# A change to a kernel

A Trainium2 kernel in Tile. Each change is traced through the code before it is run; then its result is given, and at the end why.

## The inputs

From the reference program:

~~~python
kernel_name = 'mk_gnn_preln_d1_gnn_r8_49c34e'
_drawn_inputs = setup_inputs
def setup_inputs(seed: int=0):
    np.random.seed(seed)
    _w = jnp.asarray
    def _rec_inputs():
        import jax
        import jax.numpy as jnp
        _gk = jax.random.key(seed)
        x = -0.000202 + 1 * jax.random.normal(jax.random.fold_in(_gk, 1), (12500, 128), jnp.float32)
        _s = jax.random.randint(jax.random.fold_in(_gk, 2), (200000,), 0, 12500, jnp.int32)
        _d = jax.random.randint(jax.random.fold_in(_gk, 3), (200000,), 0, 12500, jnp.int32)
        _loop = jnp.arange(12500, dtype=jnp.int32)
        src = jnp.concatenate([_s, _d, _loop])
        dst = jnp.concatenate([_d, _s, _loop])
        _o = jnp.argsort(dst, stable=True)
        src = src[_o]
        dst = dst[_o]
        edge_attr_64 = 0.000155561 + 1.00019 * jax.random.normal(jax.random.fold_in(_gk, 11), (412500, 64), jnp.float32)
        return (x, src, dst, edge_attr_64)
    x, src, dst, edge_attr_64 = _rec_inputs()
    def _L0_gnn_setup():
        import jax, jax.numpy as jnp
        import numpy as np
        N_NODES, N_EDGES = (6250, 75000)
        NODE_DIM, EDGE_DIM = (128, 64)
        H, HD = (4, 32)
        key = jax.random.key(seed)
        k = jax.random.split(key, 6)
        node_features = jax.random.normal(k[0], (N_NODES, NODE_DIM), jnp.float32)
        edge_indices = jax.random.randint(k[1], (2, N_EDGES), 0, N_NODES, jnp.int32)
        edge_features = jax.random.normal(k[2], (N_EDGES, EDGE_DIM), jnp.float32)
        W_node = jax.random.normal(k[3], (H * HD, NODE_DIM), jnp.float32) / np.sqrt(NODE_DIM).astype(np.float32)
        W_edge = jax.random.normal(k[4], (H * HD, EDGE_DIM), jnp.float32) / np.sqrt(EDGE_DIM).astype(np.float32)
        a = jax.random.normal(k[5], (H, 3 * HD), jnp.float32)
        return {'node_features': node_features, 'edge_indices': edge_indices, 'edge_features': edge_features, 'W_node': W_node, 'W_edge': W_edge, 'a': a}
    _L0_gnn_all = _L0_gnn_setup()
    _L0_gnn_in = {k: v for k, v in _L0_gnn_all.items() if k in ('W_node', 'W_edge', 'a')}
    del _L0_gnn_all
    return {'x': x, 'src': src, 'dst': dst, 'edge_attr_64': edge_attr_64, 'L0_gnn_W_node': _L0_gnn_in['W_node'], 'L0_gnn_W_edge': _L0_gnn_in['W_edge'], 'L0_gnn_a': _L0_gnn_in['a']}
def setup_inputs(seed=0):
    import zlib
    import numpy as np
    out = dict(_drawn_inputs(seed))
    spreads = {}
    factors = {}
    for name, (base, spread) in spreads.items():
        noise = np.random.default_rng([zlib.crc32(name.encode()), seed]).standard_normal(out[name].shape)
        drawn = base * np.exp(spread * noise) if base else spread * noise
        out[name] = jnp.asarray(drawn.astype(out[name].dtype))
    for name, factor in factors.items():
        out[name] = (out[name] * factor).astype(out[name].dtype)
    return out
~~~

## The kernel

This version passes the check below. Parts that the changes do not touch are left out, as marked.

~~~python
from contextlib import ExitStack
import concourse.bass as bass
import concourse.tile as tile
from concourse import mybir
from concourse.bass import ds
from concourse.masks import make_identity
from concourse._compat import with_exitstack
F32 = mybir.dt.float32
# ... lines 9 to 14 stand in the diff
ENG = mybir.EngineType
P = 128
N = 12500
D = 128
E = 412500
K = 64
H = 4
HD = D // H
T = 7
CE = T * P
CT = 2 * T
NCH = -(-E // CE)
LAST = -(-(E - (NCH - 1) * CE) // P)
SB = 4
CB = 2 * SB - 1
NBT = -(-NCH // CB)
ALONE = 4
NSC = -(-(NCH + CB) // 2)
NC2 = NSC * 2
HALF = 4 * P
MB = 2
MC = MB * CB
W = 32
RING = 3
AHEAD = 4
EARLY = 4
NB = -(-N // P)
NQ = NB * (P // W)
GB = 7
XB = 9
LOOSE = 1
RAW = (T * CB, 2 * XB)
XS = 3
R = 2 * SB * H
NQT = P // R
AW = HD + 3
# ... lines 51 to 57 stand in the diff
ROWSEMS = 8
WIDE = ROW * 4
NODE = H * 4
LEVELS = 5
RINGS = 8192
RL = 32
SPROWS = 112
FRONT = 64
ACTROWS = 112
MIDDLE = 16
WHILE = 32
# ... lines 69 to 74 stand in the diff
    return min(P, E - c * CE - t * P)
def chunk_of(b):
    return min(b * CB, NCH)
def by_row(b):
    return (1 if b % EVERY == 0 or b == LOOSE + 1 else 2) if LOOSE < b < NBT else 0
def act_rows(b):
    return 0 if b <= LOOSE + 1 else MIDDLE if b == NBT - 1 else ACTROWS
def merges():
    pairs = [(b, b + MB - 1) for b in range(0, NBT - ALONE, MB)]
    return pairs + [(b, b) for b in range(len(pairs) * MB, NBT)]
def merge_of(b):
# ... lines 86 to 91 stand in the diff
        last = (b0 + n) * P + 2 * W
        b = next((b for _, b in merges() if chunk_of(b + 1) * CE * N >= last * E), NBT - 1)
        got.append((b0, n, b if b0 + n < NB else NBT - 1))
        b0 += n
    return got
# ... lines 97 to 101 left out
def kernel_body(
    ctx: ExitStack,
    tc: tile.TileContext,
# ... lines 105 to 110 stand in the diff
    w_edge: bass.AP,
    a_col: bass.AP,
    out: bass.AP,
):
    nc = tc.nc
    NG = -(-NC2 // P)
    const = ctx.enter_context(tc.tile_pool(name="const", bufs=1))
# ... lines 118 to 124 left out
    ident = const.tile([P, P], F32, name="ident")
# ... lines 126 to 131 left out
    eps = const.tile([P, 1], F32, name="eps")
    nc.gpsimd.memset(eps, EPS)
    rcol = const.tile([P, 1], F32, name="rcol")
# ... lines 135 to 154 stand in the diff
    nc.gpsimd.memset(logits, 0.0)
    pen_sb = const.tile([R, CE + 1], F32, name="pen_sb")
    nc.gpsimd.memset(pen_sb, 0.0)
    total = const.tile([1, 1], I32, name="total")
# ... lines 159 to 163 left out
    carry_m = const.tile([P, 1], F32, name="carry_m")
# ... lines 165 to 175 left out
    opening = ctx.enter_context(tc.tile_pool(name="ring0", bufs=1))
    second = ctx.enter_context(tc.tile_pool(name="ring1", bufs=1))
# ... lines 178 to 181 left out
    with (
        tc.manual_schedule(),
        tc.tile_pool(name="prep3", bufs=2) as p3,
        tc.tile_pool(name="prep1", bufs=1) as p1,
        tc.tile_pool(name="prep2", bufs=2) as p2,
        tc.tile_pool(name="prep_ps1", bufs=1, space=bass.MemoryType.PSUM) as pp1,
        tc.tile_pool(name="prep_ps", bufs=2, space=bass.MemoryType.PSUM) as pps,
    ):
        early = [index(b) for b in range(2)]
        raw = [opening.tile([P, T * CB, ROW], F32, name="hs"), second.tile([P, T * CB, ROW], F32, name="hs")]
        for k, n in enumerate(RAW):
            for i in range(n):
                nc.gpsimd.indirect_dma_start(
# ... lines 195 to 200 stand in the diff
        for s in range(2):
            nc.scalar.dma_start(we[:, s, :], w_edge)
        ac = p1.tile([P, 3], F32, name="ac")
        nc.scalar.dma_start(ac, a_col)
        first = p1.tile([P, 1], F32, name="first")
# ... lines 206 to 211 left out
        prf = p1.tile([P, 2], F32, name="prf")
        nc.vector.tensor_copy(prf, pr)
        nc.vector.tensor_copy(rcol, prf[:, 0:1])
        nc.vector.tensor_scalar(tsel, riota[:, 0:P // W], prf[:, 1:2], None, op0=OP.is_equal)
# ... lines 216 to 223 stand in the diff
            for g in range(NG):
                n = min(P, NC2 - g * P)
                dch = p3.tile([P, XB, D], F32, name="xg", bufs=5).rearrange("p b d -> p (b d)")[:, :CE].bitcast(I32)
# ... lines 227 to 293 left out
        def normalize(u):
            s = u.s
            u.hn = p2.tile([P, XS, D], F32, name="hn", bufs=3)
            for i in range(u.m):
# ... lines 298 to 301 left out
                else:
                    nc.scalar.activation(u.hn[:, i, :], s.x[:, k, :].rearrange("p b d -> p (b d)"), AF.Identity,
                                         scale=s.rstd[:, k], bias=s.shift[:, k])
        def turn(u):
            pt = pps.tile([P, XS, P], F32, name="pt")
            for i in range(u.m):
# ... lines 308 to 314 stand in the diff
            for i in range(u.m):
                nc.tensor.matmul(u.ph[:, i, :], u.hT[:, i, :], wall, start=True, stop=True)
# ... lines 317 to 332 left out
            turned = p1.tile([NB, P, H], F32, name="turned")
# ... lines 334 to 344 left out
        for _ in range(5):
# ... lines 346 to 362 left out
        pa = pp1.tile([P, 2 * H], F32, name="pw")
# ... lines 364 to 373 left out
        def chunk_ranges():
# ... lines 375 to 385 left out
            low, top = lines()
            nc.vector.tensor_copy(low, pb[0])
            nc.vector.tensor_tensor_scan(top, low, low, 0.0, op0=OP.max, op1=OP.max)
            off, bi = lines()
            bi = bi.bitcast(I32)
            nc.vector.tensor_tensor(off, low, top, op=OP.is_lt)
# ... lines 392 to 398 stand in the diff
                                    float(NODE), None, op0=OP.mult)
            yield
            bl, qn = lines()
            bl = bl.bitcast(I32)
# ... lines 403 to 408 stand in the diff
            nc.vector.tensor_scalar(bl, bi, W - 1, None, op0=OP.bitwise_and)
            nc.vector.tensor_copy(last, bl)
            nc.vector.tensor_scalar(later, last, rcol, None, op0=OP.is_gt)
# ... lines 412 to 423 left out
        done = ahead - 2
        full = None
# ... lines 426 to 460 left out
        for _ in ranges:
            pass
    stack = ctx.enter_context(ExitStack())
    work = stack.enter_context(tc.tile_pool(name="work", bufs=1))
    rings = [opening, second, stack.enter_context(tc.tile_pool(name="ring2", bufs=1))]
    ps = stack.enter_context(tc.tile_pool(name="ps", bufs=1, space=bass.MemoryType.PSUM))
    bank = ps.tile([P, T * R + W + GB * 4 + MC * 2 + (LEVELS - 1) * T * CB], F32, name="exr")
    ex_ps = bank[:, :T * R].rearrange("p (t r) -> p t r", t=T)
    rows_ps = bank[:, T * R:T * R + W]
    em_ps = bank[:, T * R + W:T * R + W + GB * 4]
# ... lines 471 to 476 stand in the diff
    odd = work.tile([P, CB * T], I32, name="odd")
    pick = work.tile([P, T, CB, W * H // 2], F32, name="pick")
    class Batch:
        pass
    def load(s):
        c0 = s.c0
        s.eft = work.tile([P, SB, CE], F32, name="eft")
        nc.sync.dma_start(s.eft, ef[c0 * K:c0 * K + SB * P, :].rearrange("(j p) e -> p j e", p=P))
    def load_near(s):
        _, at = nc.values_load_multi_w_load_instructions(
            least_b[0:1, s.b, :s.chunks], engines=[ENG.SP], min_val=0, max_val=(NB * P - W) * NODE,
            skip_runtime_bounds_check_because="a dst is at most N, and N + W at most NB * P")
# ... lines 489 to 498 left out
            s.pick = rings[NBT % RING].tile([P, T * CB, ROW], F32, name="hs").rearrange("p i c -> p (i c)")[
                :, :T * CB * n].rearrange("p (t q k) -> p t q k", t=T, q=CB)
        nc.scalar.copy(s.pick[:, :, :s.chunks, :], lw[:, None, :s.chunks, :n].to_broadcast([P, T, s.chunks, n]))
    def choose(s):
# ... lines 503 to 508 left out
        for k in range(LEVELS):
# ... lines 510 to 513 left out
            else:
                more = lw[:, None, :s.chunks, n:].to_broadcast([P, T, s.chunks, n])
            nc.vector.copy_predicated(s.pick[:, :, :s.chunks, :n], bit[:, :, :, None].to_broadcast([P, T, s.chunks, n]), more)
    def open_rows(s):
        if s.hs is not None:
            return
        s.hs = raw[s.b] if s.b < 2 else rings[s.b % RING].tile([P, T * CB, ROW], F32, name="hs")
        s.left = P * by_row(s.b)
        s.by_act = act_rows(s.b)
    def clear_rows(s):
        s.tiles = []
        for t in range(T):
# ... lines 526 to 532 stand in the diff
            hold = nc.gpsimd.memset(gate, 0.0)
            tc.add_manual_dep(hold.ins, behind.ins.name,
                              mybir.DependencyInfo(mybir.DependencyClass.Sync, mybir.DependencyReason.DATA))
# ... lines 536 to 544 left out
    def by_itself(load, group, sems, done, k):
# ... lines 546 to 548 left out
        tc.no_tile_sem_insts.add(load.ins.name)
    def row_by_row(s, engine, kind, n):
        last = s.left
        s.left = max(0, last - n)
        some = last - s.left
        while last > s.left:
            first = max(s.left, last - RL, (last - 1) // P * P)
            _, at = nc.values_load_multi_w_load_instructions(
                row_at[s.b - 2:s.b - 1, first:last], engines=[kind], min_val=0, max_val=(NB * P - 1) * WIDE,
                skip_runtime_bounds_check_because="a src is below N, and N at most NB * P")
# ... lines 559 to 562 left out
            last = first
        return n - some
    def act_some(b, n):
        if b < NBT:
# ... lines 567 to 572 stand in the diff
        tc.declare_fence(wait.ins, group=group)
    def load_pen(s):
        s.pen = pen_sb
        rows = pens[s.c0:s.c0 + CB, :]
# ... lines 577 to 580 left out
    def on_half(s, step):
        tc.declare_no_dep(step.ins, group=f"z{s.b + 1}", reason="the next batch has the other 32 partitions")
        tc.add_manual_dep(step.ins, s.made.ins.name, mybir.DependencyInfo(mybir.DependencyClass.Sync, mybir.DependencyReason.DATA))
    def begin(s):
        s.z = z_ps[s.b % 2 * R:(s.b % 2 + 1) * R, :]
        for part in (slice(0, HALF), slice(HALF, CE)):
# ... lines 587 to 590 left out
    def mark(s):
# ... lines 592 to 596 left out
        dst = s.ends[:, :, 1, :]
        nc.vector.tensor_scalar(dk.rearrange("p (q t) -> p q t", t=T), dst, W - 1, None, op0=OP.bitwise_and)
        key = work.tile([P, CB * T], F32, name="key")
        nc.vector.tensor_scalar(key, away, float(W), float(W), op0=OP.is_ge, op1=OP.mult)
        nc.vector.tensor_tensor(key, key, dk, op=OP.add)
        for q0 in range(0, s.chunks, 2):
            n = min(2, s.chunks - q0)
            k = key[:, q0 * T:(q0 + n) * T].rearrange("p (q t) -> p q t", t=T)
            nc.vector.tensor_tensor(s.hot[:, :, q0:q0 + n, :].rearrange("p t q r -> p q t r"),
                                    rows_ps[:, None, None, :].to_broadcast([P, n, T, W]),
# ... lines 607 to 614 stand in the diff
        open_weights(s)
        weigh_part(s, 0, EARLY if s.b == NBT - 1 else T, before)
    def open_weights(s):
        s.zst = work.tile([P, T, R], F32, name="zst")
        s.att = work.tile([P, BUF], F32, name="a")[:R, :CE]
        s.up = ps.tile([P, BANKS * 512], F32, name="up")[:R, :CE]
        s.m = work.tile([P, BUF], F32, name="m")[:R, :CE]
        s.both = work.tile([P, 2, T, R], F32, name="both")
    def weigh_part(s, t0, t1, before):
        zst, att, up, m, both = s.zst, s.att, s.up, s.m, s.both
# ... lines 625 to 654 left out
    def end_in_parts(s):
        nc.vector.memset(s.pen[:, EARLY * P:EARLY * P + 1], -BIG)
        spans = ((0, EARLY), (EARLY, T))
# ... lines 658 to 662 left out
        sums = []
        def keep(i):
            nc.scalar.copy(r[:, :, 1 + i::len(spans)], sums[i])
        for i, (t0, t1) in enumerate(spans):
            if i:
                landed(nc.vector, "late", late_sems, late_done, 0, s.hs[:, EARLY * CB:, :], s.ends[:, :, :, :])
                weigh_part(s, t0, t1, None)
            else:
# ... lines 671 to 677 stand in the diff
                if held[q] <= t0:
                    nc.vector.memset(sums[i][:, :, q], 0.0)
# ... lines 680 to 689 left out
    def add_up(s, pa, q, t0, t1):
        for t in range(t0, t1):
            for h in range(H):
                scattered[s.b] = nc.tensor.matmul(
                    pa[h * W:(h + 1) * W, q * AW:(q + 1) * AW], s.hot[:, t, q, :],
# ... lines 695 to 701 stand in the diff
            add_up(s, pa, q, 0, T)
    merged, scattered = {}, {}
    def collect(s):
        first, last = merge_of(s.b)
        if s.b == first:
            n = chunks_of(first, last)
            r = work.tile([P, AW * (MC + 1)], F32, name="r")
# ... lines 709 to 718 stand in the diff
        step = n // count
        breaks = new[:, c0:c0 + n] if breaks is None else breaks.rearrange("p c k -> p (c k)")
        flat = (AW - 1) * (n + 1)
        ended = c0 + count == NCH
        up = ps.tile([P, BANKS * 512], F32, name="up")
# ... lines 724 to 739 left out
        scale = up[:, 512:512 + MC]
# ... lines 741 to 746 left out
        part = r[:, :HD + 1, 1:n + 1]
        nc.vector.tensor_tensor(part, part, scale[:, None, :n].to_broadcast([P, HD + 1, n]), op=OP.mult)
        val = work.tile([P, CE], F32, name="up")[:, :flat].rearrange("p (d c) -> p d c", d=AW - 1)
# ... lines 750 to 754 left out
        put = up[:, :MC * 2 * AW].rearrange("p (c j d) -> p c j d", c=MC, j=2)
        nc.vector.tensor_tensor(put[:, :count, :, AW - 1], here,
                                run[:, step:n + 1:step, None].to_broadcast([P, count, 2]), op=OP.mult)
        for k in range(2):
            nc.vector.tensor_tensor(put[:, :count, k, :AW - 1], val[:, :, step:n + 1:step].rearrange("p d c -> p c d"),
                                    here[:, :, k:k + 1].to_broadcast([P, count, AW - 1]), op=OP.mult)
        for i0 in range(0, count, CB):
# ... lines 762 to 769 stand in the diff
        nc.sync.dma_start(dch[:n, :], dstc[g * P:g * P + n, :])
        return dch[:n, :]
    def highest(g, dch):
        n = min(P, NC2 - g * P)
        nc.vector.memset(ext[:, g, 1:2], 0.0)
        nc.vector.tensor_reduce(ext[:n, g, 1:2], dch, AX.X, OP.max)
    def count_windows():
        far = work.tile([P, NG], I32, name="far")
        nc.vector.tensor_tensor(far, ext[:, :, 1], ext[:, :, 0], op=OP.subtract)
# ... lines 779 to 785 stand in the diff
        return row
# ... lines 787 to 794 stand in the diff
        nc.vector.memset(need, 0.0)
        for b0, n, b in parts():
            c = chunk_of(b + 1)
            if c < NCH:
                nc.vector.memset(need[:, c:c + 1], float((b0 + n) * (P // W)))
# ... lines 800 to 807 stand in the diff
        if xg is None:
            xg = pool.tile([P, GB, D], F32, name="xg")
        nc.sync.dma_start(xg[:, :full, :], x[b0 * P:(b0 + full) * P, :].rearrange("(b p) d -> p b d", p=P))
        if full < n:
# ... lines 812 to 833 stand in the diff
        for h in range(H):
            for s in range(4):
                nc.tensor.matmul(po[s * W:(s + 1) * W, h // 2, h % 2, :n, :],
                                 ident[:, h * W:(h + 1) * W], w4[:, :n, s, :], start=True, stop=True,
                                 tile_position=(0, s * W))
        for k in range(2):
            cols = xg[:, :n, k * 2 * HD:(k + 1) * 2 * HD].rearrange("p b (h d) -> p h b d", d=HD)
            nc.vector.tensor_tensor(cols, po[:, k, :, :n, :], cols, op=OP.add)
        def store():
            nc.sync.dma_start(out[b0 * P:(b0 + full) * P, :].rearrange("(b p) d -> p b d", p=P), xg[:, :full, :])
            if full < n:
                nc.scalar.dma_start(out[(b0 + full) * P:N, :], xg[:left, full, :])
        return store
# ... lines 847 to 861 left out
    def rows_late(s):
        n = RAW[1]
        nc.vector.reciprocal(s.rstd, s.rstd)
# ... lines 865 to 875 stand in the diff
                        nc.vector.tensor_scalar(hn[:, i, :], s.x[:, k, :].rearrange("p b d -> p (b d)"),
                                                s.rstd[:, k], shift[:, k], op0=OP.mult, op1=OP.add)
                    else:
                        nc.scalar.activation(hn[:, i, :], s.x[:, k, :].rearrange("p b d -> p (b d)"), AF.Identity,
                                             scale=s.rstd[:, k], bias=shift[:, k])
# ... lines 881 to 887 stand in the diff
                for i in range(XS):
                    nc.tensor.matmul(ph[:, i, :], turned[u - 1][:, i * P:(i + 1) * P], wall, start=True, stop=True)
                rows = s.hs[:, (u - 1) * XS:u * XS, :]
                nc.scalar.copy(rows, ph)
                nc.vector.memset(rows[:, :, :EROW].rearrange("p b (h k) -> p b h k", h=H)[:, :, :, HD:HD + 2], 1.0)
    batches = {}
    def batch(b):
        if b not in batches:
            s = batches[b] = Batch()
            s.b = b
            s.hs = None
            s.c0 = chunk_of(b)
            s.chunks = chunk_of(b + 1) - s.c0
        return batches[b]
    stores = []
    def close(s, coming=NBT):
        first, last = merge_of(s.b)
        if s.b != last:
            return
        merge(chunk_of(first), chunks_of(first, last), *merged.pop(first))
        if any(behind == last for _, _, behind in parts()):
# ... lines 909 to 915 stand in the diff
        load_near(batch(0))
        batch(0).hs = raw[0]
# ... lines 918 to 930 left out
        for b in range(NBT - 1):
# ... lines 932 to 951 left out
            if b:
                more = max(SPROWS - front, batch(b + 1).left)
                more = row_by_row(batch(b + 1), nc.sync, ENG.SP, more)
                if 2 < b < NBT - 2:
                    row_by_row(batch(b + 2), nc.sync, ENG.SP, min(more, max(0, batch(b + 2).left - act_rows(b + 2))))
            if b == NBT - 2:
                spread(batch(b + 1))
                choose(batch(b + 1))
# ... lines 960 to 973 stand in the diff
                spread(batch(b + 1))
            act_some(b + 2, MIDDLE)
# ... lines 976 to 980 left out
            if dch is not None:
                highest(b - 2, dch)
            if b == NBT - 3:
                mark(batch(b + 1))
# ... lines 985 to 993 stand in the diff
                        held_x[b0] = load_part(work, b0, n)
                collect(s)
                close(s)
            if b + 2 < NBT:
# ... lines 998 to 1000 left out
        for store in stores:
            store()
        stores.clear()
        kept = rings[(NBT - 2) % RING].tile([P, T * CB, ROW], F32, name="hs").rearrange("p i c -> p (i c)")[
            :, :GB * D].rearrange("p (b d) -> p b d", d=D)
        for b0, n, behind in parts():
# ... lines 1007 to 1012 left out
    work = stack.enter_context(tc.tile_pool(name="rest", bufs=1))
    ps = stack.enter_context(tc.tile_pool(name="rest_ps", bufs=1, space=bass.MemoryType.PSUM))
    def window():
# ... lines 1016 to 1027 left out
        for s in range(P // W):
            ptn = ps.tile([P, NB], F32, name="pz")
            for h in range(H):
                nc.tensor.matmul(ptn[h * W:(h + 1) * W, :], ident[s * W:(s + 1) * W, s * W:(s + 1) * W],
# ... lines 1032 to 1037 stand in the diff
        nc.vector.tensor_reduce(first, hit, AX.X, OP.max)
# ... lines 1039 to 1044 stand in the diff
            nc.vector.tensor_reduce(got[:, i:i + 1], hit, AX.X, OP.add)
        nc.vector.tensor_tensor(left_row, left_row, sel, op=OP.subtract)
        start = work.tile([1, 2], F32, name="start")
        nc.vector.scalar_tensor_tensor(start, got[:, 0:1].to_broadcast([1, 2]), float(W), got[:, 1:3],
                                       op0=OP.mult, op1=OP.add)
        none = work.tile([1, 1], F32, name="none")
        nc.vector.tensor_scalar(none, first, 0.0, 1e6, op0=OP.is_equal, op1=OP.mult)
# ... lines 1052 to 1055 left out
        low = work.tile([1, 2], F32, name="low")
# ... lines 1057 to 1070 left out
        hs = work.tile([P, CT, ROW], F32, name="hs")
# ... lines 1072 to 1076 left out
        pst = ps.tile([P, 2], F32, name="pz")
# ... lines 1078 to 1084 left out
        nc.vector.tensor_scalar(far, rel, float(W), float(W), op0=OP.is_ge, op1=OP.mult)
        nc.vector.tensor_scalar(rel, rel, 0.0, float(W), op0=OP.is_lt, op1=OP.mult)
# ... lines 1087 to 1105 left out
        nc.scalar.activation(pen, hot, AF.Identity, scale=BIG, bias=neg_big)
        pz = ps.tile([P, CE], F32, name="pz2")
        for part in (slice(0, HALF), slice(HALF, CE)):
# ... lines 1109 to 1111 left out
        pzt = ps.tile([P, T, W], F32, name="pz")
# ... lines 1113 to 1128 left out
        for c in range(2):
            g = work.tile([P, T, H, W], F32, name="g")
            t = slice(c * T, (c + 1) * T)
            nc.vector.tensor_tensor(g, pen[:, t, None, :].to_broadcast([P, T, H, W]),
                                    z[:, t, :, None].to_broadcast([P, T, H, W]), op=OP.add)
            pg = ps.tile([P, T * P], F32, name="pg")
            for i in range(T):
                nc.tensor.transpose(pg[:, i * P:(i + 1) * P], g[:, i, :, :].rearrange("p h r -> p (h r)"), ident)
# ... lines 1137 to 1143 stand in the diff
            nc.vector.tensor_copy(tm[:, 0, :], tt)
            nc.vector.tensor_tensor(tm[:, 1, :], mm, u, op=OP.max)
            nc.vector.tensor_tensor(fade[:, c, :], mm, tm[:, 1, :], op=OP.subtract)
            nc.vector.tensor_copy(mm, tm[:, 1, :])
# ... lines 1148 to 1171 left out
        pa = ps.tile([P, 2, H * AW], F32, name="pa")
        pas = work.tile([P, 2, H * AW], F32, name="pas")
        t2 = ps.tile([P, 2, AW], F32, name="pt")
        for c in range(2):
# ... lines 1176 to 1178 left out
            for i in range(T):
                k = i % 4
                nc.tensor.matmul(pa[k * W:(k + 1) * W, c, :], hot[:, c * T + i, :],
                                 hs[:, c * T + i, :EROW],
                                 start=(i < 4), stop=(i + 4 >= T), tile_position=(0, k * W))
        nc.scalar.copy(pas, pa)
        for h in range(H):
# ... lines 1186 to 1198 stand in the diff
        nc.vector.tensor_scalar(done, rest, 0.0, None, op0=OP.is_le)
        rounds = nc.values_load(done[0:1, 0:1], min_val=0, max_val=1)
        with tc.For_i(0, rounds, 1):
# ... lines 1202 to 1208 stand in the diff
    with tc.For_i(0, windows, 1):
        window()
    for store in stores:
        store()
def kernel(x, src, dst, edge_attr_64, L0_gnn_W_node, L0_gnn_W_edge, L0_gnn_a):
# ... lines 1214 to 1216 left out
    def padded(v, fill):
        full = np.full((NC2 * CE,) + v.shape[1:], fill, v.dtype)
# ... lines 1219 to 1222 left out
    f = padded(np.asarray(edge_attr_64), 0).reshape(NC2, CE, K).transpose(0, 2, 1)
    arrays = {
        "x": np.ascontiguousarray(x),
        "ends": np.ascontiguousarray(
# ... lines 1227 to 1232 stand in the diff
        "w_edge": np.ascontiguousarray(L0_gnn_W_edge),
        "a_col": np.ascontiguousarray(
            np.asarray(L0_gnn_a).reshape(H, 3, HD).transpose(0, 2, 1)).reshape(D, 3),
    }
    nc = bacc.Bacc("TRN2", target_bir_lowering=False, num_devices=1, dynamic_dma_scratch_size=RINGS)
    args = [nc.dram_tensor(f"in_{k}", v.shape, mybir.dt.from_np(v.dtype), kind="ExternalInput").ap()
            for k, v in arrays.items()]
    args.append(nc.dram_tensor("out_0", (N, D), F32, kind="ExternalOutput").ap())
# ... lines 1241 to 1244 left out
~~~

## The check

Each version is built for the chip and then run in the instruction-level simulator with its race detector on. The run must end, and the outputs must be finite and agree with the reference within bounds. A version can fail by a data race, a semaphore race, a deadlock, NaN or inf, wrong values, a read of memory that it has not written, or a refusal by the build. The simulator fills memory that was never written with NaN and refuses most reads of bytes that still belong to an earlier tile. Tile gives a tile its slot at its first write; tiles of one tag take their slots in the order in which the code first writes them, while other ready work may be reordered; a deadlock over slots is found when the kernel is built.

## Change 1, to the kernel above

~~~diff
--- before.py
+++ after.py
@@ -9,6 +9,7 @@
 BF16 = mybir.dt.bfloat16
 I32 = mybir.dt.int32
 U8 = mybir.dt.uint8
+U16 = mybir.dt.uint16
 AF = mybir.ActivationFunctionType
 OP = mybir.AluOpType
 AX = mybir.AxisListType
@@ -51,7 +52,7 @@
 HB = HD + 1
 EROW = H * AW
 ROW = EROW + H
-RUN = 512
+RUN = 256
 BUF = max(CE, MC * 2 * AW, CB * H * AW)
 BANKS = 2
 BIG = 2.0**100
@@ -69,6 +70,10 @@
 EVERY = 4
 HEADROWS = 32
 EPS = 1e-5
+PT = 2
+PQ = 2
+COLS = NB * P
+WQ = 50
 def tiles_of(c):
     return 0 if c >= NCH else T if c < NCH - 1 else LAST
 def rows_of(c, t):
@@ -86,6 +91,10 @@
     return next((i, j) for i, j in merges() if i <= b <= j)
 def chunks_of(first, last):
     return chunk_of(last + 1) - chunk_of(first)
+def picked(b):
+    return range(PQ, PQ + PT) if LOOSE < b < NBT else range(0)
+def base_of(b):
+    return sum(4 * n for _, n, behind in parts() if behind < b)
 def parts():
     got, b0 = [], 0
     for n in [GB] * (NB // GB - 1) + [GB - GB // 2, GB // 2]:
@@ -105,6 +114,7 @@
     x: bass.AP,
     ends: bass.AP,
     lone: bass.AP,
+    kept: bass.AP,
     dstc: bass.AP,
     ef: bass.AP,
     w_node: bass.AP,
@@ -135,20 +145,25 @@
     pid_c = const.tile([P, 1], I32, name="pid_c")
     nc.gpsimd.iota(pid_c, pattern=[[0, 1]], base=0, channel_multiplier=1)
     floor = const.tile([P, NC2], F32, name="floor")
-    acc = const.tile([P, NQ, AW], F32, name="acc")
+    bulk = const.tile([P, COLS + WQ * AW], F32, name="bulk")
+    feats = bulk[:, :COLS]
+    acc = bulk[:, COLS:].rearrange("p (q d) -> p q d", d=AW)
     spared = [0]
     def spare(n):
         spared[0] += n
-        return acc.rearrange("p q d -> p (q d)")[:, spared[0] - n:spared[0]]
-    lastm = const.tile([P, NC2, 2], F32, name="lastm")
+        return bulk[:, COLS + spared[0] - n:COLS + spared[0]]
+    wall = const.tile([P, ROW], F32, name="wall")
+    cols = const.tile([P, PT * P], U16, name="cols")
+    fresh = const.tile([P, 1], I32, name="fresh")
+    lastm = const.tile([P, NC2, 2], U8, name="lastm")
     new = const.tile([P, NC2], F32, name="new")
     shared = const.tile([P, NC2], I32, name="shared")
     q0 = shared[0:1, :]
+    q_rel = shared[W:W + 1, :]
     row_at = shared[P // 2:P // 2 + NBT - 2, :2 * P]
     least_b = const.tile([1, NBT, CB + 1], I32, name="least_b")
     wa3 = const.tile([P, SB, R], F32, name="wa3")
     ext = const.tile([P, NG, 2], F32, name="ext")
-    base = const.tile([1, NC2], F32, name="base")
     bad = const.tile([1, NC2], F32, name="bad")
     left_row = bad[:, :NSC]
     logits = const.tile([P, T, R], F32, name="logits")
@@ -195,6 +210,8 @@
                     out=raw[k][:, i, :D], out_offset=None, in_=x[:, :],
                     in_offset=bass.IndirectOffsetOnAxis(ap=early[k][:, i % CB, 0, i // CB:i // CB + 1], axis=0))
         nc.scalar.dma_start(row_at, lone)
+        cols_i = p1.tile([P, PT * P], I32, name="cols_i")
+        nc.scalar.dma_start(cols_i[P // 2:P // 2 + NBT - 2, :], kept)
         wn = p1.tile([P, D], F32, name="wn")
         nc.scalar.dma_start(wn, w_node)
         we = p1.tile([P, 2, K], F32, name="we")
@@ -216,8 +233,8 @@
         nc.vector.tensor_scalar(rsame, riota, rcol, None, op0=OP.is_equal)
         nc.vector.memset(ext, 0.0)
         nc.vector.memset(wa3, 0.0)
-        wall = spare(ROW)
         nc.vector.memset(wall, 0.0)
+        nc.vector.memset(fresh, 1)
         tn = p1.tile([P, NB, H], F32, name="tn")
         loaded = []
         def load_extents():
@@ -308,7 +325,11 @@
                 nc.tensor.transpose(pt[:, i, :], u.hn[:, i, :], ident)
             u.pt = pt
         def keep_turned(u):
-            u.hT = p2.tile([P, XS, P], F32, name="hT", bufs=3)
+            if u.s.raw:
+                u.hT = p2.tile([P, XS, P], F32, name="hT", bufs=3)
+            else:
+                at = (u.s.b0 + u.i0) * P
+                u.hT = feats[:, at:at + u.m * P].rearrange("p (i n) -> p i n", n=P)
             nc.vector.tensor_scalar(u.hT[:, :u.m, :], u.pt[:, :u.m, :], 0.0, None, op0=OP.max)
         def project(u):
             u.ph = pps.tile([P, XS, ROW], F32, name="ph")
@@ -392,7 +413,6 @@
             nc.vector.scalar_tensor_tensor(off, pb[1], 0.0, off, op0=OP.is_lt, op1=OP.max)
             yield
             nc.vector.tensor_copy(bad, off[0:1, :])
-            nc.vector.scalar_tensor_tensor(base, bad, -float(W), low[0:1, :], op0=OP.mult, op1=OP.add)
             nc.vector.scalar_tensor_tensor(floor, off, -1e6, low, op0=OP.mult, op1=OP.add)
             nc.vector.tensor_copy(bi, top)
             nc.vector.tensor_scalar(least_b[:, :, :CB], bi[0:1, :NBT * CB].rearrange("o (b c) -> o b c", c=CB),
@@ -403,6 +423,7 @@
             nc.vector.tensor_scalar(bl, bi, 5, None, op0=OP.arith_shift_right)
             nc.vector.tensor_scalar(row_at, row_at, float(WIDE), None, op0=OP.mult)
             nc.vector.tensor_copy(q0, bl[0:1, :])
+            nc.vector.tensor_copy(cols[P // 2:, :], cols_i[P // 2:, :])
             nc.vector.tensor_copy(qn, bl)
             yield
             later, last = lines()
@@ -471,6 +492,14 @@
     here_ps = bank[:, T * R + W + GB * 4:T * R + W + GB * 4 + MC * 2].rearrange("p (c j) -> p c j", j=2)
     bits_ps = bank[:, T * R + W + GB * 4 + MC * 2:].bitcast(I32).rearrange("p (k i) -> p k i", k=LEVELS - 1)
     z_ps = ps.tile([2 * R, CE], F32, name="z")
+    picked_ps = ps.tile([P, 512], F32, name="picked")
+    sums_ps = ps.tile([P, 4 * RUN], F32, name="pa")
+    made = [sums_ps[:, 3 * RUN:3 * RUN + EROW], picked_ps[:, PT * P:PT * P + EROW]]
+    summed = [0]
+    def open_sums():
+        summed[0] += 1
+        at = summed[0] % 3 * RUN
+        return sums_ps[:, at:at + RUN]
     nc.scalar.copy(rows_ps, riota)
     hot = work.tile([P, T, CB, W], F32, name="hot")
     away = work.tile([P, CB * T], I32, name="away")
@@ -526,7 +555,7 @@
             for q in range(s.chunks):
                 if t >= tiles_of(s.c0 + q) or rows_of(s.c0 + q, t) < P:
                     nc.vector.memset(s.hs[:, t * CB + q, :], 0.0)
-                if t < tiles_of(s.c0 + q) and t * CB + q >= (RAW[s.b] if s.b < 2 else by_row(s.b)):
+                if t < tiles_of(s.c0 + q) and t * CB + q >= (RAW[s.b] if s.b < 2 else by_row(s.b)) and t * CB + q not in picked(s.b):
                     s.tiles.append((t, q))
     def gather(s, behind=None):
         if behind is not None:
@@ -567,6 +596,24 @@
             n = min(n, batch(b).by_act)
             batch(b).by_act -= n
             row_by_row(batch(b), nc.scalar, ENG.Activation, n)
+    def pick_columns(s):
+        for k, i in enumerate(picked(s.b)):
+            for first in range(0, P, RL):
+                _, at = nc.values_load_multi_w_load_instructions(
+                    cols[P // 2 + s.b - 2:P // 2 + s.b - 1, k * P + first:k * P + first + RL], engines=[ENG.PE],
+                    min_val=0, max_val=COLS - 1, skip_runtime_bounds_check_because="a src is below N, and N at most NB * P")
+                for j, v in enumerate(at, k * P + first):
+                    nc.tensor.matmul(picked_ps[:, j:j + 1], ident, feats[:, ds(v, 1)], start=True, stop=True)
+    def keep_columns(s, k):
+        s.columns = getattr(s, "columns", {})
+        s.columns[k] = work.tile([P, P], F32, name=f"columns{k}")
+        nc.vector.tensor_copy(s.columns[k], picked_ps[:, k * P:(k + 1) * P])
+    def make_rows(s, k):
+        nc.tensor.matmul(made[k], s.columns[k], wall[:, :EROW], start=True, stop=True)
+    def put_rows(s, k):
+        i = picked(s.b)[k]
+        nc.vector.tensor_copy(s.hs[:, i, :EROW], made[k])
+        nc.vector.memset(s.hs[:, i, :EROW].rearrange("p (h k) -> p h k", h=H)[:, :, HD:HD + 2], 1.0)
     def landed(engine, group, sems, done, k, *what):
         wait = engine.wait_ge(sems[k], done[k], synchronizes=[engine.lower_ap(w) for w in what])
         tc.declare_no_dep(wait.ins, group=group, reason="the semaphore counts these loads")
@@ -607,8 +654,10 @@
                                     k[:, :, :, None].to_broadcast([P, n, T, W]), op=OP.is_equal)
     def weigh(s, before):
         if s.b:
+            last = EARLY * CB if s.b == NBT - 1 else T * CB
+            spans = [(RAW[1], last)] if s.b == 1 else [(by_row(s.b), PQ), (PQ + PT, last)]
             landed(nc.vector, f"rows{s.b}", row_sems, row_done, s.b % ROWSEMS,
-                   s.hs[:, RAW[1] if s.b == 1 else by_row(s.b):EARLY * CB if s.b == NBT - 1 else T * CB, :],
+                   *[s.hs[:, i:j, :] for i, j in spans if i < j],
                    *([s.ends[:, :, :, :]] if s.b < NBT - 1 else []))
         if by_row(s.b):
             landed(nc.vector, f"lone{s.b}", lone_sems, lone_done, s.b % ROWSEMS, s.hs[:, :by_row(s.b), :])
@@ -671,7 +720,7 @@
                 weigh(s, None)
             if i:
                 keep(i - 1)
-            pa = ps.tile([P, RUN], F32, name="pa", bufs=3)
+            pa = open_sums()
             sums.append(pa[:, :s.chunks * AW].rearrange("p (q d) -> p d q", d=AW))
             held = [min(tiles_of(s.c0 + q), t1) for q in range(s.chunks)]
             for q in range(s.chunks):
@@ -695,7 +744,7 @@
                     s.hs[:, t * CB + q, h * AW:(h + 1) * AW],
                     start=(t == t0), stop=(t == t1 - 1), tile_position=(0, h * W))
     def scatter(s):
-        pa = ps.tile([P, RUN], F32, name="pa", bufs=3)
+        pa = open_sums()
         s.sums = pa[:, :CB * AW].rearrange("p (q d) -> p d q", d=AW)
         for q in range(CB):
             multiply(s, q, 0, T)
@@ -709,10 +758,21 @@
             merged[first] = r[:, :AW * (n + 1)].rearrange("p (d c) -> p d c", d=AW),
         at = 1 + s.c0 - chunk_of(first)
         nc.scalar.copy(merged[first][0][:, :, at:at + CB], s.sums)
+    def near_columns():
+        ranges = sorted({base_of(b) for b in range(NBT)})
+        for at in ranges:
+            c = [chunk_of(b) for b in range(NBT + 1) if base_of(min(b, NBT - 1)) == at]
+            part = slice(c[0], chunk_of(max(b for b in range(NBT) if base_of(b) == at) + 1))
+            nc.vector.tensor_scalar(q_rel[:, part], q0[:, part], float(-at), 0.0, op0=OP.add, op1=OP.max)
+        nc.vector.tensor_scalar(q_rel[:, :NCH], q_rel[:, :NCH], float(WQ - 2), None, op0=OP.min)
+    def shift_sums(n, done):
+        keep = min(WQ - 4 * n, NQ - 4 * done)
+        nc.vector.tensor_copy(acc[:, :keep, :], acc[:, 4 * n:4 * n + keep, :])
+        nc.vector.memset(acc[:, keep:, :], 0.0)
     def columns(c, k):
         _, got = nc.values_load_multi_w_load_instructions(
-            q0[0:1, c:c + k], engines=[ENG.DVE], min_val=0, max_val=NQ - 2,
-            skip_runtime_bounds_check_because="a dst is at most N, so its column is at most N // W")
+            q_rel[0:1, c:c + k], engines=[ENG.DVE], min_val=0, max_val=WQ - 2,
+            skip_runtime_bounds_check_because="near_columns keeps them from 0 to WQ - 2")
         return got
     def merge(c0, count, r, breaks=None):
         n = count if breaks is None else 2 * count
@@ -762,8 +822,8 @@
             if i0:
                 got = columns(c0 + i0, min(CB, count - i0))
             for i, v in enumerate(got):
-                cols = acc[:, ds(v, 2), :]
-                nc.vector.tensor_tensor(cols, cols, put[:, i0 + i, :, :], op=OP.add)
+                sums = acc[:, ds(v, 2), :]
+                nc.vector.tensor_tensor(sums, sums, put[:, i0 + i, :, :], op=OP.add)
     def load_chunks(g):
         n = min(P, NC2 - g * P)
         dch = work.tile([P, CE], I32, name="up")
@@ -779,7 +839,7 @@
         nc.vector.tensor_scalar(far, far, 5, None, op0=OP.arith_shift_right)
         more = work.tile([P, NG], F32, name="more")
         nc.vector.tensor_copy(more, far)
-        row = ps.tile([P, RUN], F32, name="pa", bufs=3)[:1, :NC2]
+        row = picked_ps[:1, :NC2]
         for g in range(NG):
             n = min(P, NC2 - g * P)
             nc.tensor.matmul(row[:, g * P:g * P + n], more[:n, g:g + 1], ident[:n, :n], start=True, stop=True)
@@ -787,8 +847,12 @@
     def add_windows(row):
         both = work.tile([1, NC2], F32, name="both")
         nc.vector.tensor_tensor(both, row, bad, op=OP.add)
+        late_f = work.tile([1, 1], F32, name="late_f")
+        nc.vector.tensor_reduce(late_f, both, AX.X, OP.add)
+        nc.vector.tensor_copy(both, row)
         by_step = both.rearrange("p (s c) -> p s c", c=2)
         nc.vector.tensor_tensor(left_row, by_step[:, :, 0], by_step[:, :, 1], op=OP.max)
+        nc.vector.tensor_scalar(left_row, left_row, 1.0, None, op0=OP.add)
         sum_f = work.tile([1, 1], F32, name="sum_f")
         nc.vector.tensor_reduce(sum_f, left_row, AX.X, OP.add)
         need = work.tile([P, CE], F32, name="up")[0:1, :NC2]
@@ -800,8 +864,17 @@
         nc.vector.tensor_tensor(both, q0, need, op=OP.is_lt)
         more_f = work.tile([1, 1], F32, name="more_f")
         nc.vector.tensor_reduce(more_f, both, AX.X, OP.add)
-        nc.vector.tensor_scalar(more_f, more_f, 1.0, None, op0=OP.min)
-        nc.vector.tensor_tensor(total, more_f, sum_f, op=OP.max)
+        nc.vector.tensor_tensor(late_f, late_f, more_f, op=OP.add)
+        nc.vector.memset(need, float(NQ))
+        for b in range(NBT):
+            if b == NBT - 1 or base_of(b + 1) > base_of(b):
+                c = chunk_of(b + 1) - 1
+                nc.vector.memset(need[:, c:c + 1], float(base_of(b) + WQ - 2))
+        nc.vector.tensor_tensor(both[:, :NCH], q0[:, :NCH], need[:, :NCH], op=OP.is_gt)
+        nc.vector.tensor_reduce(more_f, both[:, :NCH], AX.X, OP.add)
+        nc.vector.tensor_tensor(late_f, late_f, more_f, op=OP.add)
+        nc.vector.tensor_scalar(late_f, late_f, 1.0, None, op0=OP.min)
+        nc.vector.tensor_tensor(total, late_f, sum_f, op=OP.mult)
     held_x = {}
     def load_part(pool, b0, n, xg=None):
         full = min(n, (N - b0 * P) // P)
@@ -812,22 +885,21 @@
             nc.vector.memset(xg[:, full, :], 0.0)
             nc.sync.dma_start(xg[:N - (b0 + full) * P, full, :], x[(b0 + full) * P:N, :])
         return xg
-    def finish(pool, psum, tag, em, b0, n):
-        q = slice(b0 * 4, (b0 + n) * 4)
+    def finish(pool, psum, tag, em, b0, n, sums):
         full = min(n, (N - b0 * P) // P)
         left = N - (b0 + full) * P
         xg = held_x.pop(b0, None)
         if xg is None:
             xg = load_part(pool, b0, n)
         em = em[:, :n * 4]
-        nc.scalar.activation(em, acc[:, q, AW - 1], AF.Exp, scale=-1.0)
+        nc.scalar.activation(em, sums[:, :, AW - 1], AF.Exp, scale=-1.0)
         rest = pool.tile([P, GB * 4], F32, name="rest")[:, :n * 4]
-        nc.vector.tensor_scalar(rest, acc[:, q, HD + 1], -1.0, float(E), op0=OP.mult, op1=OP.add)
+        nc.vector.tensor_scalar(rest, sums[:, :, HD + 1], -1.0, float(E), op0=OP.mult, op1=OP.add)
         nc.vector.tensor_tensor(em, em, rest, op=OP.mult)
-        nc.vector.tensor_tensor(em, em, acc[:, q, HD], op=OP.add)
+        nc.vector.tensor_tensor(em, em, sums[:, :, HD], op=OP.add)
         nc.vector.reciprocal(em, em)
         wgt = pool.tile([P, BUF], F32, name="a")[:, :GB * 4 * HD].rearrange("p (q d) -> p q d", d=HD)
-        nc.vector.tensor_tensor(wgt[:, :n * 4, :], acc[:, q, :HD], em[:, :, None].to_broadcast([P, n * 4, HD]),
+        nc.vector.tensor_tensor(wgt[:, :n * 4, :], sums[:, :, :HD], em[:, :, None].to_broadcast([P, n * 4, HD]),
                                 op=OP.mult)
         w4 = wgt.rearrange("p (b s) d -> p b s d", s=4)
         po = psum.tile([P, 2, 512], F32, name=tag)[:, :, :2 * GB * HD].rearrange("p k (h b d) -> p k h b d", h=2, d=HD)
@@ -865,11 +937,12 @@
         shift = spare(n)
         nc.vector.scalar_tensor_tensor(shift, s.mean2, -0.5, s.rstd, op0=OP.mult, op1=OP.mult)
         both = ps.tile([P, BANKS * 512], F32, name="up")
-        more = ps.tile([P, RUN], F32, name="pa", bufs=3)
+        more = picked_ps
         turned = {}
+        rooms = [(spare(XS * D), spare(XS * P)) for _ in range(2)]
         for u in range(n // XS + 1):
             if u * XS < n:
-                hn = spare(XS * D).rearrange("p (i d) -> p i d", d=D)
+                hn = rooms[u % 2][0].rearrange("p (i d) -> p i d", d=D)
                 for i in range(XS):
                     k = slice(u * XS + i, u * XS + i + 1)
                     if i == XS - 1:
@@ -881,7 +954,7 @@
                 pt = (more if u % 2 else both)[:, :XS * P]
                 for i in range(XS):
                     nc.tensor.transpose(pt[:, i * P:(i + 1) * P], hn[:, i, :], ident)
-                turned[u] = spare(XS * P)
+                turned[u] = rooms[u % 2][1]
                 nc.vector.tensor_scalar(turned[u], pt, 0.0, None, op0=OP.max)
             if u:
                 ph = both[:, 512:512 + XS * ROW].rearrange("p (i c) -> p i c", c=ROW)
@@ -909,7 +982,10 @@
             act_some(coming, WHILE)
         for b0, n, behind in parts():
             if behind == last:
-                stores.append(finish(work, ps, "up", em_ps, b0, n))
+                at = 4 * b0 - base_of(last)
+                stores.append(finish(work, ps, "up", em_ps, b0, n, acc[:, at:at + 4 * n, :]))
+        if last < NBT - 1 and base_of(last + 1) > base_of(last):
+            shift_sums((base_of(last + 1) - base_of(last)) // 4, base_of(last + 1) // 4)
     with tc.manual_schedule():
         for k in range(AHEAD):
             batch(k).ends = early[k]
@@ -960,14 +1036,19 @@
                 mark(batch(b + 1))
             weigh(s, before)
             load_pen(batch(b + 1))
+            coming = batch(b + 1)
+            for k in range(1, len(picked(b + 1))):
+                keep_columns(coming, k)
             if b < NBT - 2:
                 mark(s)
             for store in stores:
                 store()
             stores.clear()
-            if b == 4 + NG:
-                add_windows(counts)
+            for k in range(len(picked(b + 1))):
+                make_rows(coming, k)
             scatter(s)
+            for k in range(len(picked(b + 1))):
+                put_rows(coming, k)
             if b == 0:
                 rows_late(batch(1))
             if b < NBT - 2:
@@ -985,9 +1066,13 @@
             if b + 2 < NBT:
                 begin(batch(b + 2))
             if b == 2 + NG:
-                counts = count_windows()
+                add_windows(count_windows())
             if b == 1:
-                nc.scalar.copy(acc.rearrange("p q d -> p (q d)"), carry_m.to_broadcast([P, NQ * AW]))
+                nc.scalar.copy(acc.rearrange("p q d -> p (q d)"), carry_m.to_broadcast([P, WQ * AW]))
+                near_columns()
+            if b + 2 < NBT:
+                pick_columns(batch(b + 2))
+                keep_columns(batch(b + 2), 0)
             if soon:
                 for b0, n, behind in parts():
                     if behind == b and not held_x:
@@ -1032,6 +1117,12 @@
                                  tn[s * W:(s + 1) * W, :, h], start=True, stop=True,
                                  tile_position=(s * W, h * W))
             nc.vector.tensor_copy(tq.rearrange("p (b s) -> p b s", s=P // W)[:, :, s], ptn)
+        everything = bulk[:, :NQ * AW]
+        full = everything.rearrange("p (q d) -> p q d", d=AW)
+        zero = work.tile([P, 1], F32, name="zero")
+        nc.vector.memset(zero, 0.0)
+        nc.vector.copy_predicated(everything, fresh.to_broadcast([P, NQ * AW]), zero.to_broadcast([P, NQ * AW]))
+        nc.vector.memset(fresh, 0)
         hit = work.tile([1, NSC], F32, name="hit")
         nc.vector.scalar_tensor_tensor(hit, left_row, 0.0, down, op0=OP.is_gt, op1=OP.mult)
         first = work.tile([1, 1], F32, name="first")
@@ -1039,6 +1130,12 @@
         sel = work.tile([1, NSC], F32, name="sel")
         nc.vector.tensor_scalar(sel, down, first, None, op0=OP.is_equal)
         got = work.tile([1, 3], F32, name="got")
+        lows = ps.tile([P, 512], F32, name="pz")[:1, :NC2]
+        for g in range(NG):
+            n = min(P, NC2 - g * P)
+            nc.tensor.matmul(lows[:, g * P:g * P + n], ext[:n, g, 0:1], ident[:n, :n], start=True, stop=True)
+        base = work.tile([1, NC2], F32, name="base")
+        nc.vector.tensor_scalar(base, lows, -float(W), None, op0=OP.add)
         rows = [base.rearrange("p (s c) -> p s c", c=2)[:, :, c] for c in range(2)]
         for i, row in enumerate([left_row] + rows):
             nc.vector.tensor_tensor(hit, sel, row, op=OP.mult)
@@ -1137,7 +1234,7 @@
             zmax = work.tile([P, 1], F32, name="zmax")
             nc.vector.tensor_reduce(zmax, pg, AX.X, OP.max)
             tt = tq[:, ds(q[c], 2)]
-            mm = acc[:, ds(q[c], 2), AW - 1]
+            mm = full[:, ds(q[c], 2), AW - 1]
             u = work.tile([P, 2], F32, name="u")
             nc.vector.scalar_tensor_tensor(u, tt, zmax, mask[:, c, :], op0=OP.add, op1=OP.mult)
             tm = work.tile([P, 2, 2], F32, name="tm")
@@ -1186,13 +1283,13 @@
             nc.tensor.matmul(t2[h * W:(h + 1) * W, :, :], rsame, pas[:, :, h * AW:(h + 1) * AW],
                              start=True, stop=True, tile_position=(0, h * W))
         for c in range(2):
-            cols = acc[:, ds(q[c], 2), :AW - 1]
+            sums = full[:, ds(q[c], 2), :AW - 1]
             t3 = work.tile([P, 2, AW - 1], F32, name="t3")
             nc.vector.tensor_tensor(t3, t2[:, c, None, :AW - 1].to_broadcast([P, 2, AW - 1]),
                                     mask[:, c, :, None].to_broadcast([P, 2, AW - 1]), op=OP.mult)
-            old = cols[:, :, :HD + 1]
+            old = sums[:, :, :HD + 1]
             nc.vector.tensor_tensor(old, old, fade[:, c, :, None].to_broadcast([P, 2, HD + 1]), op=OP.mult)
-            nc.vector.tensor_tensor(cols, cols, t3, op=OP.add)
+            nc.vector.tensor_tensor(sums, sums, t3, op=OP.add)
         rest = work.tile([1, 1], F32, name="left")
         nc.vector.tensor_reduce(rest, left_row, AX.X, OP.max)
         done = work.tile([1, 1], I32, name="done")
@@ -1202,7 +1299,8 @@
             for b0, n, behind in parts():
                 if behind == NBT - 1:
                     held_x[b0] = load_part(work, b0, n, kept)
-                store = finish(work, ps, "pg", ps.tile([P, GB * 4], F32, name="pz"), b0, n)
+                store = finish(work, ps, "pg", ps.tile([P, GB * 4], F32, name="pz"), b0, n,
+                               full[:, 4 * b0:4 * (b0 + n), :])
                 if behind < NBT - 1:
                     store()
     windows = nc.values_load(total[0:1, 0:1], min_val=0, max_val=NCH * NQ)
@@ -1227,6 +1325,8 @@
             np.stack([s, d.reshape(NC2, T, P)], axis=1).reshape(NC2 * 2 * T, P).T),
         "lone": np.ascontiguousarray(
             s[2 * CB:NBT * CB].reshape(NBT - 2, CB, T, P)[:, :2, 0, :]).reshape(NBT - 2, 2 * P),
+        "kept": np.ascontiguousarray(
+            s[2 * CB:NBT * CB].reshape(NBT - 2, CB, T, P)[:, PQ:PQ + PT, 0, :]).reshape(NBT - 2, PT * P),
         "dstc": d.reshape(NC2, CE),
         "ef": np.ascontiguousarray(f).reshape(NC2 * K, CE),
         "w_node": np.ascontiguousarray(L0_gnn_W_node),
~~~

### Trace

1. The diff in order:
   - `U16` is added and `RUN` becomes 256. `PT=PQ=2`, `COLS=12544` and `WQ=50` are added, with `picked` and `base_of`.
   - A new DRAM input `kept` arrives. `bulk` holds `feats` (12544 columns) and a 50-column `acc`. `wall`, `cols` (U16) and `fresh` are const tiles, `lastm` is U8, `q_rel` is partition 32 of `shared`, and `base` goes.
   - Prep loads `cols_i`, converts it, and stores turned features in `feats`.
   - PSUM: `picked_ps` (one bank) and `sums_ps` (two banks) replace tag `pa` with three slots.
   - `clear_rows` and `weigh` exclude picked slots. `pick_columns`, `keep_columns`, `make_rows` and `put_rows` are added.
   - `near_columns`, `shift_sums` and `q_rel` register loads are added. `add_windows` moves to b = 2+NG with new tests.
   - `finish` takes `sums`, `rows_late` reuses two rooms, and the window clears `bulk` and rebuilds `base`.

2. PSUM space. `exr` is 224+32+28+28+196 = 508 columns, one bank. `z` takes 2, `picked` 1, `sums_ps` 2 and `up` 2, so 8 banks. `CB*AW` = 245 fits in 256. `made[1]` spans 256..395 of its bank, and `made[0]` spans 768..907 of `sums_ps`. It fits exactly.

3. SBUF. NCH = 461, NC2 = 468, NBT = 66. `bulk` is 57176 bytes against 54880, so +2296. `wall` is +576, `cols` +512, `fresh` +4, `lastm` −2808 and `base` −1872. Const falls by 1292 bytes. `columns0` and `columns1` add 1024 in `work` and `cols_i` adds 1024 in prep. Both phases end slightly smaller, apart from scalars and padding.

4. Does `spare` still fit in 50*35 = 1750 floats? `rows_late` takes 18 + 2*(384+384) = 1554, leaving 196. `wall` no longer takes any. Earlier `spare` calls are in omitted lines, as is the body of `lines()`, so this stays open without a printed overflow.

5. Is a room in `rows_late` overwritten while live? At u=2, `hn` and `turned[2]` take room 0. `turned[0]` was last read by the u=1 matmul, traced before. Accesses overlap in one tile, so Tile orders them.

6. Indices of the picked rows. The host slices chunks 2 and 3 with t=0, and `picked` gives slots 2 and 3 = t*CB+q. Batch 2 reads partition 64 of `cols` and batch 65 reads partition 127. `kept` has NBT−2 = 64 rows, filling partitions 64..127 of `cols_i`, so the copy `cols[P // 2:, :]` reads only written bytes. Batch 65 has 6 chunks, so slots 2 and 3 exist and are full tiles.

7. Values. Each pick computes ident.T @ `feats[:, v]`, one fp32 column with the features on partitions. `make_rows` then gives columns.T @ wall, which is [edge, 140]. `put_rows` sets HD and HD+1 of each head to 1, as `rows_late` does. It leaves columns 140..143 unwritten. Printed consumers stop earlier: `add_up` reads up to h*AW+AW ≤ 140. The `weigh_part` body is omitted, so a read of 140..143 cannot be excluded, but none is shown.

8. Does `feats` hold every node? `at = (u.s.b0 + u.i0) * P` with `u.m` blocks covers the non-raw units. The prep loops are omitted. Raw units keep their own `hT`. The reassignment `kept = rings[...]` comes after the DMA has consumed the argument, so the name clash is harmless.

9. Order within the loop. At b=0, `rows_late` uses `picked_ps` and then batch 2 is picked and column block 0 kept. At b=1, block 1 is kept, both products made, `scatter(s)` runs, both are put, and batch 3 is picked. At b=6, `count_windows` writes `picked_ps[:1, :468]` and `add_windows` reads it before batch 8 is picked. Batch 7's columns were consumed by then. At b=64, batch 65 gets its rows, and no pick follows.

10. Could `start=True` in a shared bank break an accumulation? `made[0]` shares a bank with the sums at 512. `make_rows` is issued wholly before `scatter`, and each q's group finishes before the next q starts. The four heads write different quadrants. The PSUM page of the Trainium skill says `first_mm` clears bits and not data, so older sums awaiting `collect` survive. Every pick is a single start/stop matmul. No partial sum is open when bits are cleared.

11. Manual waits. `clear_rows` drops slots 2 and 3 from `s.tiles`, and `weigh` drops them from the landed spans: (1,2),(4,49) or (4,49), ending at 28 for the last batch. The picked slots are written by VectorE under Tile's tracking. In-flight gathers touch other slots. The row semaphore's count is in omitted code; the list it would gather from has shrunk consistently.

12. Sliding sums. Parts are 13 of 7 blocks, then 4 and 3. The first ends behind b=5 (42 chunks), where the column reaches about 36 ≤ 48. The second ends at 70 chunks, 59−28 = 31. Merges advance 14 chunks, about 12 columns, so the worst relative column is near 28+2+12 = 42. The clamp at 48 is not met, and `ds(v, 2)` stays inside 50.

13. Shift. With n=7, `keep` = min(22, ...) = 22: source 28..49, destination 0..21, no overlap. At `done`=95, n=4, `keep` = min(34, 12) = 12: source 16..27. The remainder is zeroed. The initial fill is `carry_m` on all columns, which must be zero for sums. `finish` for the last part reads acc 0..11 with base 380. `q_rel` is filled up to NCH at b=1, where `acc` is initialised. No gap is left in the chunk ranges.

14. Late windows. A chunk spans about 27 nodes, so `far` is 0 and `late_f` should be 0. Then total = 0*sum_f = 0. `bad` is read into `both` before `left_row`, its alias, is overwritten. The window code is built but makes no trips. Its new `pz` tile fits one bank.

15. Operand legality. The U16 row is read into PE registers, where earlier loads used int32. The Trainium skill does not say whether a 2-byte register load is allowed, nor do the printed lines. Values up to 12499 convert exactly. `lastm` as U8 suits flags, but its readers are omitted. VectorE writes to PSUM stay in 4-byte dtypes, and no new instruction has two PSUM inputs.

16. Weighing. No certain fault appears. The riskiest new access is the picked column read and its PSUM reuse, closed by `keep_columns(coming, k)` before `make_rows` and by the pick after `add_windows(count_windows())`. What remains is a build refusal of the U16 load, a `spare` overflow, or an unseen read of columns 140..143. The forecast is a pass.

Verdict before the run: it passes the check (chance of passing: 75 in 100).

### Result

The version passed the check. It also gave the right result on a Trainium2 chip.

## Why change 1 passed

A near version was refused by the build:

~~~text
ValueError: Not enough space for pool "ps" with 20 kb per partition, max_allocated=0 in MemoryType.PSUM. There was 8 banks left
  Pool allocated at kernel.py:487
  line 1337, in kernel: kernel_body(tc, *args)
~~~

From that version to this one:

~~~diff
--- before.py
+++ after.py
@@ -494,6 +494,11 @@
     z_ps = ps.tile([2 * R, CE], F32, name="z")
     picked_ps = ps.tile([P, 512], F32, name="picked")
-    made_ps = ps.tile([P, RUN], F32, name="made")
-    made = [made_ps[:, :EROW], picked_ps[:, PT * P:PT * P + EROW]]
+    sums_ps = ps.tile([P, 4 * RUN], F32, name="pa")
+    made = [sums_ps[:, 3 * RUN:3 * RUN + EROW], picked_ps[:, PT * P:PT * P + EROW]]
+    summed = [0]
+    def open_sums():
+        summed[0] += 1
+        at = summed[0] % 3 * RUN
+        return sums_ps[:, at:at + RUN]
     nc.scalar.copy(rows_ps, riota)
     hot = work.tile([P, T, CB, W], F32, name="hot")
@@ -716,5 +721,5 @@
             if i:
                 keep(i - 1)
-            pa = ps.tile([P, RUN], F32, name="pa", bufs=3)
+            pa = open_sums()
             sums.append(pa[:, :s.chunks * AW].rearrange("p (q d) -> p d q", d=AW))
             held = [min(tiles_of(s.c0 + q), t1) for q in range(s.chunks)]
@@ -740,5 +745,5 @@
                     start=(t == t0), stop=(t == t1 - 1), tile_position=(0, h * W))
     def scatter(s):
-        pa = ps.tile([P, RUN], F32, name="pa", bufs=3)
+        pa = open_sums()
         s.sums = pa[:, :CB * AW].rearrange("p (q d) -> p d q", d=AW)
         for q in range(CB):
~~~

The tightest place is PSUM. The new pick path needs its own bank, and `made` needs room for two 140-column products, while the skill's PSUM page gives 8 banks of 2 KiB.

In the near version `exr` takes 1 bank, `z` 2, `up` 2, `picked` 1, `made` 1, and tag `pa` with `bufs=3` takes 3. That is 10 banks, the "20 kb per partition" of the message against "8 banks left". Each `[P, RUN]` tile of 256 floats fills only half a bank, yet is padded to a whole one.

Here `sums_ps = ps.tile([P, 4 * RUN], F32, name="pa")` holds 1024 floats, exactly 2 banks. Three quarters rotate through `open_sums`, and the fourth is `made[0]`. `made[1]` lies in `picked_ps`. The total is 1+2+2+1+2 = 8. `RUN = 256` makes this possible, since `CB * AW` is 245.

Sharing a bank could have lost sums. `make_rows` is traced before `scatter`, its matmul is a single start/stop, and each `q` finishes its group before the next. By the PSUM page, `first_mm` clears bits and leaves data, so finished sums survive. Engines meeting in one bank are ordered by Tile's same-bank tracking. No quarter crosses a bank boundary.

The trace in hindsight. The forecast was right. Step 2 decided it: 508 columns for `exr`, then 1+2+1+2+2 = 8 banks, with `made[0]` at 768..907. Step 10 closed the cleared bits, but neither it nor any other step asked about ScalarE reading one half of a bank while TensorE writes the other.

The result settles the open doubts of step 15 (the U16 register load builds and runs), step 4 (no harmful `spare` overflow appeared) and step 7 (no harmful read of columns 140..143 appeared). Steps 4, 7, 8 and 11 rested partly on left-out lines. The window path, which step 14 puts at no trips, is shown by this result only to build.

To carry over. When a change adds PSUM tiles to a full pool, count each tile and each of its `bufs` as whole banks. Where smaller tiles are packed into one, check that no accumulation is open in a shared bank and quadrant when another `start=True` lands there.
